# A change to a kernel

A Trainium2 kernel in raw Bass. Each change is traced through the code before it is run; then its result is given, and at the end why.

## The inputs

From the reference program:

~~~python
kernel_name = 'mk_metaformer_d2_conv_nchw2048_r4_70dbf0'
~~~

The reference program's inputs, by name, type and shape:

~~~text
x: float32 [4, 512, 16, 16]
L0_conv_w1: float32 [64, 512]
L0_conv_b1: float32 [64]
L0_conv_w2: float32 [64, 512]
L0_conv_b2: float32 [64]
L0_conv_w3: float32 [512, 512]
L0_conv_b3: float32 [512]
L0_conv_alpha: float32 [1]
L0_ffn_ln_weight: float32 [512]
L0_ffn_router_weight: float32 [512, 16]
L0_ffn_gate_up_proj: float32 [16, 512, 2048]
L0_ffn_down_proj: float32 [16, 1024, 512]
L0_ffn_shared_gate_w: float32 [512, 1024]
L0_ffn_shared_up_w: float32 [512, 1024]
L0_ffn_shared_down_w: float32 [1024, 512]
L1_conv_W: float32 [512, 512, 9, 1]
L1_conv_b: float32 [512]
L1_ffn_w1: float32 [1408, 512]
L1_ffn_w2: float32 [1408, 512]
L1_ffn_w3: float32 [512, 1408]
~~~

## The kernel

This version passes the check below. Parts that the changes do not touch are left out, as marked.

~~~python
from contextlib import ExitStack
import numpy as np
import concourse.bass as bass
from concourse import mybir
from concourse.alu_op_type import AluOpType as ALU
FP32 = mybir.dt.float32
BF16 = mybir.dt.bfloat16
U32 = mybir.dt.uint32
F16 = mybir.dt.float16
F8 = mybir.dt.float8e4
ACT = mybir.ActivationFunctionType
AX = mybir.AxisListType
P = 128
BATCH, C, IMH, IMW = 4, 512, 16, 16
SP = IMH * IMW
TOK = BATCH * SP
NT = TOK // P
KC = C // P
D = 64
EXPERTS, TOPK = 16, 4
FF = 1024
CAP = 320
MAX_ROUNDS = -(-TOK // CAP)
ROUND_SLOTS = EXPERTS * CAP
SLOTS = MAX_ROUNDS * ROUND_SLOTS
UNIT_COLS = -(-CAP // P)
SLOT_COLS = (MAX_ROUNDS * EXPERTS + 1) * UNIT_COLS
NARROW = 2 * P
# ... lines 29 to 33 left out
GROUP = 4
ABS_PARTS = 4
ABS_TILES = 4
FH = FF // P
PIECE = 2048
PIECES = 6
RING = 3
HALF = TOK // 2
DOWN_K = 4
# ... lines 43 to 48 stand in the diff
    v, cols = gu_view(piece), slice(j * 256, (j + 1) * 256)
    return [(v[:, :, 0, :], gate[:, :, cols]), (v[:, :, 1, :], up[:, :, cols])]
def shared_sources(io):
    return (io["sgate"].rearrange("(k p) f -> p k f", p=P), io["sup"].rearrange("(k p) f -> p k f", p=P),
# ... lines 53 to 55 left out
    V, n = nc.vector, out.shape[-1]
# ... lines 57 to 64 left out
def attention_and_routing(nc, io, keep):
    ctx = ExitStack()
    with ctx:
        def sb(name, shape, dt=FP32):
            return ctx.enter_context(nc.sbuf_tensor(name, shape, dt))
        def bank(name):
            return ctx.enter_context(nc.psum_tensor(name, [P, 512], FP32))
        def sem(name):
            return ctx.enter_context(nc.semaphore(name))
        raw = keep["raw"]
        x_cm = raw[:, :, :].rearrange("p a (k t) -> p (a k) t", k=KC // 2)
        x_tm = keep["x_tm"]
        xn_tm = sb("xn_tm", [P, NT, C])
        xn_cm = sb("xn_cm", [P, KC, TOK])
        w12 = sb("w12", [P, KC, 2 * D])
        w3 = sb("w3", [P, KC, C])
        b12 = sb("b12", [D, 2])
        b3 = sb("b3", [P, C])
        part = sb("part", [P, C])
        alpha = sb("alpha", [P, 1])
        lnw = sb("lnw", [P, C])
        router = sb("router", [P, KC, EXPERTS])
# ... lines 87 to 92 left out
        psum_row = sb("psum_row", [P, NT])
        gain = sb("gain", [P, NT])
        prob_t = sb("prob_t", [P, 2, SP])
        stats1 = sb("stats1", [P, NT, 6])
# ... lines 97 to 105 stand in the diff
        top_at = sb("top_at", [P, NT, 8], U32)
        top_at_f = sb("top_at_f", [P, NT, TOPK])
        elog = sb("elog", [P, NT, EXPERTS])
        esum = sb("esum", [P, NT])
        resum = sb("resum", [P, NT])
        etop = sb("etop", [P, NT, TOPK])
        expert_ids = sb("expert_ids", [P, EXPERTS])
        onehot = sb("onehot", [P, TOPK, NT, EXPERTS])
        mask = sb("mask", [P, NT, EXPERTS])
        before = sb("before", [P, NT, EXPERTS])
        totals = sb("totals", [P, NT, EXPERTS])
        run = sb("run", [P, NT + 1, EXPERTS])
        wraps = sb("wraps", [P, MAX_ROUNDS, NT, EXPERTS])
        slot_e = sb("slot_e", [P, NT, EXPERTS])
        base = sb("base", [P, EXPERTS])
        picked = sb("picked", [P, TOPK, NT, EXPERTS])
# ... lines 122 to 124 left out
        room = sb("room", [P, MAX_ROUNDS, EXPERTS])
# ... lines 126 to 132 left out
        ternary, inv_ws = keep["ternary"], keep["inv_ws"]
        ident = keep["ident"]
        aff, slots, rounds = keep["aff"], keep["slots"], keep["rounds"]
        token_ids, narrow, places = keep["token_ids"], keep["narrow"], keep["places"]
# ... lines 137 to 142 left out
        x_in = [sem(f"x_in{n}") for n in range(BATCH)]
# ... lines 144 to 169 left out
        zn_ready = sem("zn_ready")
        zn_turned = sem("zn_turned")
        zn_cm_ready = sem("zn_cm_ready")
        routed = sem("routed")
        shifted_ready = sem("shifted_ready")
# ... lines 175 to 187 stand in the diff
        def _(sp):
            for n in range(BATCH):
                sp.dma_start(x_cm[:, :, n * SP:(n + 1) * SP],
                             io["x"][n].rearrange("(k p) h w -> p k (h w)", p=P)).then_inc(x_in[n], 16)
            sp.wait_ge(w_in, 9 * 16)
            for i, name in enumerate(("f1", "f2", "f3")):
                sp.dma_start(weights[:, i, :].rearrange("p (k m) -> p k m", m=io[name].shape[1]),
                             io[name].rearrange("(k p) m -> p k m", p=P)).then_inc(last_in[i], 16)
            sp.wait_ge(x_turned, NT)
# ... lines 197 to 206 stand in the diff
            pool.memset(ident[:, :], 0.0).then_inc(pool_step, 1)
            pool.memset(ones[:, :], 1.0).then_inc(pool_step, 1)
            pool.wait_ge(pool_step, 2)
            pool.affine_select(out=ident[:, :], in_=ident[:, :], compare_op=ALU.not_equal, fill=1.0,
# ... lines 211 to 213 left out
            pool.iota(expert_ids[:, :], pattern=[[1, EXPERTS]], base=0, channel_multiplier=0,
                      allow_small_or_imprecise_dtypes=True).then_inc(const_ready, 1)
            pool.iota(base[:, :], pattern=[[CAP, EXPERTS]], base=0, channel_multiplier=0,
# ... lines 217 to 228 left out
        def _(act):
# ... lines 230 to 234 left out
            act.dma_start(b3[:, :], io["b3"].rearrange("(a b) -> a b", a=1).to_broadcast([P, C])).then_inc(w_in, 16)
            act.dma_start(alpha[:, :], io["alpha"].rearrange("(a b) -> a b", a=1).to_broadcast([P, 1])).then_inc(w_in, 16)
            act.dma_start(lnw[:, :], io["lnw"].rearrange("(a b) -> a b", a=1).to_broadcast([P, C])).then_inc(w_in, 16)
            act.dma_start(router[:, :, :], io["router"].rearrange("(k p) m -> p k m", p=P)).then_inc(w_in, 16)
            for t in range(NT):
                act.wait_ge(x_turned, t + 1)
                nc.scalar.copy(x_tm[:, t, :], pa[t % 2][:, :]).then_inc(x_kept, 1)
            def xn_copy(t):
                act.wait_ge(xn_turned, t + 1)
                nc.scalar.copy(xn_cm[:, :, t * P:(t + 1) * P],
# ... lines 245 to 258 left out
            def sum_abs(j):
                i, part = divmod(j, ABS_PARTS)
                n = KC * W1 // ABS_PARTS
                if part == 0:
# ... lines 263 to 265 left out
                nc.scalar.activation(abs_w[:, 0:n], weights[:, i, part * n:(part + 1) * n], ACT.Abs,
                                     accum_out=abs_part[:, i, part:part + 1]).then_inc(abs_ready, 1)
# ... lines 268 to 270 left out
            def zn_copy(t):
# ... lines 272 to 274 left out
                nc.scalar.copy(zn_cm[:, t % 2, :, :],
# ... lines 276 to 281 left out
            for s in range(NT):
# ... lines 283 to 294 left out
                nc.scalar.copy(prob_t[:, s % 2, :], pt[:, 0:SP]).then_inc(prob_t_ready, 1)
# ... lines 296 to 309 left out
        def _(pe):
            pe.wait_ge(const_ready, 2)
            for t in range(NT):
                if t % 2 == 0:
                    pe.wait_ge(x_in[t // 2], 16)
                if t >= 2:
                    pe.wait_ge(x_kept, t - 1)
                for k in range(KC):
                    mm = nc.tensor.transpose(pa[t % 2][:, k * P:(k + 1) * P], x_cm[:, k, t * P:(t + 1) * P],
                                             ident[:, :])
                mm.then_inc(x_turned, 1)
            def turn_xn(t):
# ... lines 322 to 324 left out
                for k in range(KC):
                    mm = nc.tensor.transpose(pb[t % 2][:, k * P:(k + 1) * P], xn_tm[:, t, k * P:(k + 1) * P],
                                             ident[:, :])
# ... lines 328 to 370 left out
            def turn_zn(t):
                pe.wait_ge(zn_ready, t + 1)
# ... lines 373 to 424 left out
        def _(dve):
# ... lines 426 to 435 left out
            def normalise(tiles):
# ... lines 437 to 445 left out
                for t in tiles:
                    V.tensor_scalar(xn_tm[:, t, :], x_tm[:, t, :], mv[:, t, 0:1], rstd[:, t:t + 1],
                                    ALU.subtract, ALU.mult).then_inc(xn_ready, 1)
# ... lines 449 to 452 left out
            def add_assembly(s):
# ... lines 454 to 456 left out
                link(V.tensor_tensor(part[:, :], pa[s % 2][:, :], b3[:, :], ALU.add))
                V.scalar_tensor_tensor(x_tm[:, s, :], part[:, :], 0.0, x_tm[:, s, :],
# ... lines 459 to 468 left out
            def make_tokens(tiles):
                t0, t1 = tiles[0], tiles[-1] + 1
                settle()
                for t in tiles:
# ... lines 473 to 475 left out
                for i, t in enumerate(tiles):
                    step(V.tensor_scalar(zn(t), x_tm[:, t, :], mv1[:, t, 0:1], rstd1[:, t:t + 1],
                                         ALU.subtract, ALU.mult))
                    if i:
                        weigh(tiles[i - 1], steps[0] - 1)
                weigh(tiles[-1], steps[0])
            def weigh(t, made):
                dve.wait_ge(dve_step, made)
                V.tensor_tensor(zn(t), zn(t), lnw[:, :], ALU.mult).then_inc(zn_ready, 1)
# ... lines 485 to 492 left out
            for s in range(NT):
# ... lines 494 to 501 left out
                if s == GROUP:
                    dve.wait_ge(abs_summed, 1)
                    link(V.tensor_scalar(inv_ws[:, :], abs_all[:, :], 1.0 / (C * W1), QEPS, ALU.mult, ALU.max))
                    V.reciprocal(w_scale[:, :], inv_ws[:, :]).then_inc(scale_ready, 1)
                    make_tokens(FIRST)
                if s == GROUP + 1:
                    dve.wait_ge(scale_ready, 1)
                    link(V.tensor_scalar(weights[:, 2, :], weights[:, 2, :], w_scale[:, 2:3], ROUND, ALU.mult, ALU.add))
                if s == GROUP + 2:
# ... lines 511 to 517 left out
            link(V.tensor_copy(logits[:, :, :], pe_[:, 0:NT * EXPERTS].rearrange("p (t e) -> p t e", e=EXPERTS)))
# ... lines 519 to 524 left out
            V.tensor_tensor(elog[:, :, :], logits[:, :, :], best.to_broadcast([P, NT, EXPERTS]), ALU.subtract).then_inc(shifted_ready, 1)
            V.tensor_tensor(etop[:, :, :], top[:, :, 0:TOPK], best.to_broadcast([P, NT, TOPK]), ALU.subtract).then_inc(shifted_ready, 1)
            settle()
            link(V.tensor_copy(top_at_f[:, :, :], top_at[:, :, 0:TOPK]))
            for k in range(TOPK):
                step(V.tensor_tensor(onehot[:, k, :, :],
                                     top_at_f[:, :, k:k + 1].to_broadcast([P, NT, EXPERTS]),
                                     expert_ids[:, :].rearrange("p (o e) -> p o e", o=1).to_broadcast([P, NT, EXPERTS]),
# ... lines 533 to 544 left out
            link(V.tensor_copy(totals[:, :, :], ps[:, P:2 * P].rearrange("p (t e) -> p t e", e=EXPERTS)))
            for t in range(NT):
                link(V.tensor_tensor(run[:, t + 1, :], run[:, t, :], totals[:, t, :], ALU.add))
            link(V.tensor_tensor(before[:, :, :], ps[:, 0:P].rearrange("p (t e) -> p t e", e=EXPERTS),
                                 run[:, 0:NT, :], ALU.add))
            step(V.tensor_tensor(slot_e[:, :, :], before[:, :, :],
                                 base[:, :].rearrange("p (o e) -> p o e", o=1).to_broadcast([P, NT, EXPERTS]), ALU.add))
            for r in range(1, MAX_ROUNDS):
                step(V.tensor_scalar(wraps[:, r, :, :], before[:, :, :], float(r * CAP), float(ROUND_SLOTS - CAP),
# ... lines 554 to 563 left out
            for r in range(MAX_ROUNDS):
                step(V.tensor_scalar(room[:, r, :], run[:, NT, :], float(r * CAP + NARROW), None, ALU.is_le))
# ... lines 566 to 569 left out
            for r in range(1, MAX_ROUNDS):
                step(V.tensor_scalar(most2[:, r:r + 1], most[:, :], float(r * CAP), None, ALU.is_gt))
# ... lines 572 to 574 left out
THIRD = CAP - 2 * P
def tiles_of(n):
    return [min(P, n - j * P) for j in range(-(-n // P))]
def experts(nc, io, keep):
    ctx = ExitStack()
    with ctx:
        def sb(name, shape, dt=FP32):
            return ctx.enter_context(nc.sbuf_tensor(name, shape, dt))
        def bank(name):
            return ctx.enter_context(nc.psum_tensor(name, [P, 512], FP32))
        def sem(name):
            return ctx.enter_context(nc.semaphore(name))
        x_tm, ident, rounds, narrow = keep["x_tm"], keep["ident"], keep["rounds"], keep["narrow"]
        aff, slots, token_ids, places = keep["aff"], keep["slots"], keep["token_ids"], keep["places"]
        raw_last = sb("raw_last", [P, PIECE])
        raw = [keep["raw"][:, 0, :], keep["raw"][:, 1, :], raw_last[:, :]]
        w_hi = sb("w_hi", [P, RING, PIECE], F16)
        w_lo = sb("w_lo", [P, RING, PIECE], F16)
        rows = keep["rows"]
        slot_ids = sb("slot_ids", [P, UNIT_COLS], U32)
        lists = sb("lists", [P, SLOT_COLS], U32)
        place16 = sb("place16", [P, SLOT_COLS], F16)
        at_int = sb("at_int", [P, 2, NT * TOPK], U32)
# ... lines 598 to 605 stand in the diff
        h_lo = sb("h_lo", [P, FH, HALF], F16)
        y_sb = sb("y_sb", [P, 3, C])
        third = sb("third", [P, KC, THIRD])
        got = sb("got", [P, BACK_RING, C])
        conv, bias = got[:, 0:KC, :], got[0:1, KC, :]
        conv_hi, conv_lo = keep["conv_hi"], keep["conv_lo"]
        bias_hi, bias_lo = keep["bias_hi"], keep["bias_lo"]
        mv, rstd = keep["scan_mv"], keep["scan_rstd"]
# ... lines 614 to 618 left out
        turn_ps = [gate_ps[0], up_ps[0], gate_ps[1], up_ps[1]]
        third_ps = y_ps[2][:, 0:KC * THIRD].rearrange("p (k n) -> p k n", k=KC)
        raw_in = [sem(f"raw_in{j}") for j in range(RING)]
# ... lines 622 to 628 stand in the diff
        ids_ready = sem("ids_ready")
        rows_in = sem("rows_in")
        rows_turned = sem("rows_turned")
        x_hi_ready = sem("x_hi_ready")
        x_lo_ready = sem("x_lo_ready")
        gu_summed = sem("gu_summed")
# ... lines 635 to 637 left out
        h_ready = sem("h_ready")
# ... lines 639 to 647 left out
        conv_hi_ready = sem("conv_hi_ready")
        dve_step = sem("dve_step2")
        block = ctx.enter_context(nc.Block())
# ... lines 651 to 656 stand in the diff
            return piece.rearrange("p (k c) -> p k c", k=DOWN_K)
        def rounds_of(eng):
            return eng.value_load(rounds[0:1, 0:1], min_val=1, max_val=MAX_ROUNDS)
        @block.sync
        def _(sp):
            def load(U, j, sources):
                slot = j % RING
                sp.wait_ge(split_ready, U * (2 * PIECES) + (2 * j + 2))
                for dst, src in sources:
                    sp.dma_start(dst, src).then_inc(raw_in[slot], 16)
            def pieces(U, gate, up, down, first, last):
                for j in range(first, last):
                    if j < 4:
                        load(U, j, gate_up_piece(raw[j % RING], j, gate, up))
                    else:
# ... lines 672 to 677 stand in the diff
            pieces(0, *shared, 2, PIECES)
            sp.dma_start(conv, io["conv_w"].rearrange("(k p) m -> p k m", p=P)).then_inc(conv_in, 16)
            sp.dma_start(bias, io["conv_b"].rearrange("(a b) -> a b", a=1)).then_inc(conv_in, 16)
            n = rounds_of(sp)
            with sp.Fori(0, n) as r:
# ... lines 683 to 705 stand in the diff
                base = u * CAP
                pool.dma_start(io["slot_y"][bass.ds(base, 2 * P), :].rearrange("(j p) c -> p j c", p=P),
                               y_sb[:, 0:2, :]).then_inc(y_out, 16)
                pool.dma_start(io["slot_y"][bass.ds(base + 2 * P, CAP - 2 * P), :],
                               y_sb[0:CAP - 2 * P, 2, :]).then_inc(y_out, 16)
                pool.wait_ge(y_out, u * 32 + 32)
                pool.sem_inc(y_free, 1)
            def bring_back(source):
                for i in range(NT * TOPK):
                    k, t = divmod(i, NT)
                    if i >= BACK_RING:
                        pool.wait_ge(added, i - BACK_RING + 1)
                    pool.indirect_dma_start(
# ... lines 719 to 724 stand in the diff
            with pool.Fori(0, n * EXPERTS) as u:
                gather(u + 1)
                store(u)
            pool.wait_ge(rows_in, n * (EXPERTS * 48) + 48)
            pool.nop(nofuse=True)
# ... lines 730 to 734 left out
        def _(act):
            S = nc.scalar
            def hi(U, j, part):
                act.wait_ge(raw_in[j % RING], (U * (PIECES // RING) + j // RING) * 32 + 32)
                if j == 0:
                    act.wait_ge(gu_summed, U * FH)
                elif j == 1:
                    act.wait_ge(half_summed, U)
                elif j == 2:
                    act.wait_ge(y_summed, U)
                else:
                    act.wait_ge(gu_summed, U * FH + 2 * (j - 2))
                c = slice(part * PIECE // 2, (part + 1) * PIECE // 2)
                S.mul(w_hi[:, j % RING, c], raw[j % RING][:, c], W_SCALE).then_inc(hi_ready, 1)
            def hidden(U, m, n):
                act.wait_ge(gu_summed, U * FH + m + 1)
                S.activation(gated[:, m % 2, 0:n], gate_ps[m % 2][:, 0:n], ACT.Silu, scale=1.0 / W_SCALE).then_inc(silu_ready, 1)
                act.wait_ge(hid_ready, U * FH + m + 1 + 2)
                S.copy(h_hi[:, m, 0:n], hid[:, m % 2, 0:n]).then_inc(h_hi_ready, 1)
            def turn(i, n):
                for k in range(KC):
                    act.wait_ge(rows_turned, i * KC + k + 1)
                    S.copy(x_hi[:, k, 0:n], turn_ps[k][:, 0:n]).then_inc(x_hi_ready, 1)
            def take(u):
                act.wait_ge(y_summed, u + 2)
                act.wait_ge(y_free, u + 1)
                for j in range(2):
                    S.mul(y_sb[:, j, :], y_ps[j][:, :], 1.0 / W_SCALE)
                S.copy(y_sb[0:THIRD, 2, :], y_ps[3][0:THIRD, :]).then_inc(y_taken, 1)
# ... lines 764 to 795 stand in the diff
            V = nc.vector
            done = [0]
            def step(ins):
# ... lines 799 to 804 left out
            def lo(U, j, part):
                dve.wait_ge(hi_ready, U * (2 * PIECES) + (2 * j + part + 1))
                c = slice(part * PIECE // 2, (part + 1) * PIECE // 2)
                V.scalar_tensor_tensor(w_lo[:, j % RING, c], raw[j % RING][:, c], W_SCALE, w_hi[:, j % RING, c],
                                       ALU.mult, ALU.subtract).then_inc(split_ready, 1)
            def hidden(U, m, n):
                dve.wait_ge(silu_ready, U * FH + m + 1)
                V.scalar_tensor_tensor(hid[:, m % 2, 0:n], up_ps[m % 2][:, 0:n], 1.0 / W_SCALE, gated[:, m % 2, 0:n],
                                       ALU.mult, ALU.mult).then_inc(hid_ready, 1)
                dve.wait_ge(h_hi_ready, U * FH + m + 1)
                V.tensor_tensor(h_lo[:, m, 0:n], hid[:, m % 2, 0:n], h_hi[:, m, 0:n],
                                ALU.subtract).then_inc(h_ready, 1)
            def turn(i, n):
                for k in range(KC):
                    dve.wait_ge(x_hi_ready, i * KC + k + 1)
                    V.tensor_tensor(x_lo[:, k, 0:n], turn_ps[k][:, 0:n], x_hi[:, k, 0:n],
                                    ALU.subtract).then_inc(x_lo_ready, 1)
            def add_shared():
                dve.wait_ge(y_summed, 1)
                for t in range(len(SHARED)):
                    last = V.scalar_tensor_tensor(x_tm[:, t, :], y_ps[t][:, :], 1.0 / W_SCALE, x_tm[:, t, :], ALU.mult, ALU.add)
                last.then_inc(y_taken, 1)
            def unit(U, n, beside):
                for j in range(4):
                    for part in range(2):
                        hidden(U, 2 * j + part, n)
                        beside(2 * j + part)
                        lo(U, j + 2, part)
# ... lines 833 to 843 left out
            def find_places():
# ... lines 845 to 847 left out
                link(V.tensor_scalar(at[:, 1, :], at[:, 0, :], 1.0 / CAP, 0.5 / CAP - 0.5, ALU.mult, ALU.add))
                link(V.tensor_scalar(at[:, 1, :], at[:, 1, :], ROUND, None, ALU.add))
                link(V.tensor_scalar(at[:, 1, :], at[:, 1, :], -ROUND, None, ALU.add))
                link(V.scalar_tensor_tensor(at[:, 0, :], at[:, 1, :], float(UNIT_COLS * P - CAP), at[:, 0, :],
# ... lines 852 to 856 left out
            def mark(first, last):
                for i in range(first, last):
                    V.tensor_scalar(at_row[:, i, :], place16[:, 0:P], at[:, 0, i:i + 1], None, ALU.is_equal)
                    ins = V.tensor_scalar(at_col[:, i, :], place16[:, :], at[:, 1, i:i + 1],
                                          token_ids[:, i // TOPK:i // TOPK + 1], ALU.is_equal, ALU.mult)
                ins.then_inc(placed, 1)
# ... lines 863 to 868 stand in the diff
            dve.sem_inc(split_ready, 2 * RING)
            dve.sem_inc(hid_ready, 2)
            for j, part in FIRST_HALVES:
                if (j, part) == (1, 0):
                    turn(0, HALF)
                lo(0, j, part)
            find_places()
            mark(0, MARK)
            unit(0, HALF, beside_first)
            dve.wait_ge(conv_hi_ready, 2)
            link(V.tensor_tensor(conv, conv, conv_hi[:, :, :], ALU.subtract))
# ... lines 880 to 897 stand in the diff
            dve.wait_ge(added, NT * TOPK)
            for t in range(len(SHARED)):
                step(V.bn_stats(st[:, t, :], x_tm[:, t, :]))
            for j in range(len(SHARED)):
                t = len(SHARED) + j
                dve.wait_ge(y_summed, last + (j + 1))
# ... lines 904 to 907 left out
                step(V.bn_aggr(mv[:, t, :], st[:, t, :]))
            dve.wait_ge(dve_step, done[0])
            rsqrt(nc, link, rstd[:, :], mv[:, :, 1], 1.0, LN_C_EPS, scratch)
# ... lines 911 to 920 stand in the diff
                T.matmul(out, hi_a, lo_b, start=False, stop=False, **flags)
                return T.matmul(out, lo_a, hi_b, start=False, stop=last, **flags)
            def add_third(m, hi_w, lo_w):
                c = slice(2 * P, CAP)
                for o in range(KC):
                    oc = slice(o * P, (o + 1) * P)
                    mm = three(third_ps[:, o, :], hi_w[:, m % DOWN_K, oc], lo_w[:, m % DOWN_K, oc], h_hi[:, m, c], h_lo[:, m, c],
                               m == 0 and o == 0, m == FH - 1, skip_group_check=True)
                return mm
            def sum_lists(part):
                pe.wait_ge(placed, part + 1)
                for i in range(part * MARK, (part + 1) * MARK):
                    mm = T.matmul(y_ps[3][:, 0:SLOT_COLS], at_row[:, i, :], at_col[:, i, :], start=(i == 0),
# ... lines 934 to 940 stand in the diff
                    pe.wait_ge(split_ready, U * (2 * PIECES) + 2 * (j + 1 + RING))
                    hi_w, lo_w = gu_view(w_hi[:, j % RING, :]), gu_view(w_lo[:, j % RING, :])
                    for i in range(2):
                        m = 2 * j + i
                        pe.wait_ge(hid_ready, U * FH + m + 1)
                        for g, ps in enumerate((gate_ps[i], up_ps[i])):
                            for k in range(KC):
                                c = slice(i * P, (i + 1) * P)
                                mm = three(ps[:, 0:n], hi_w[:, k, g, c], lo_w[:, k, g, c], x_hi[:, k, 0:n], x_lo[:, k, 0:n],
                                           k == 0, k == KC - 1)
                        mm.then_inc(gu_summed, 1)
                        if beside:
                            beside(m)
                for d in range(2):
                    j = 4 + d
                    pe.wait_ge(split_ready, U * (2 * PIECES) + 2 * (j + 1 + RING))
                    if d == 0 and not (isinstance(U, int) and U == 0):
                        pe.wait_ge(y_taken, U)
                    elif d == 0:
# ... lines 960 to 1017 stand in the diff
    with ctx:
        def sb(name, shape, dt=FP32):
            return ctx.enter_context(nc.sbuf_tensor(name, shape, dt))
        def bank(name):
            return ctx.enter_context(nc.psum_tensor(name, [P, 512], FP32))
        def sem(name):
            return ctx.enter_context(nc.semaphore(name))
        x_tm, ident, state = keep["x_tm"], keep["ident"], keep["state"]
        conv_hi, conv_lo = keep["conv_hi"], keep["conv_lo"]
        bias_hi, bias_lo = keep["bias_hi"], keep["bias_lo"]
        mv, rstd = keep["scan_mv"], keep["scan_rstd"]
        ones_row = sb("ones_row", [1, SIDE], F16)
        low_row = sb("low_row", [1, SIDE], F16)
        row_hi = sb("row_hi", [P, KC, SIDE], F16)
        row_hi_low = sb("row_hi_low", [P, KC, SIDE], F16)
        row_lo = sb("row_lo", [P, KC, SIDE], F16)
        xc = sb("xc", [P, NT, C])
        step_ps = [[bank(f"step_ps{a}{b}") for b in range(2)] for a in range(2)]
        turn_ps = [bank(f"turn2_ps{a}") for a in range(4)]
# ... lines 1037 to 1060 left out
        def _(act):
            S = nc.scalar
            for t in range(NT):
                n, h = t // 2, (t % 2) * IMH // 2
                act.wait_ge(xc_turned, t + 1)
                S.copy(state[:, h:h + IMH // 2, :, n, :].rearrange("p h k w -> p k h w"),
                       turn_ps[t % 4][:, :].rearrange("p (k h w) -> p k h w", k=KC, w=IMW)).then_inc(state_ready, 1)
            def low(s):
                for g in range(2):
                    k = slice(2 * g, 2 * g + 2)
                    act.wait_ge(hi_made, 2 * s + g + 3)
                    act.nop(nofuse=True)
                    S.mul(row_hi_low[:, k, :], row_hi[:, k, :], 1.0 / LOW_SCALE).then_inc(hi_low_made, 1)
# ... lines 1074 to 1076 left out
        def _(pe):
            T = nc.tensor
            for t in range(NT):
# ... lines 1080 to 1082 left out
                for k in range(KC):
                    mm = T.transpose(turn_ps[t % 4][:, k * P:(k + 1) * P], xc[:, t, k * P:(k + 1) * P], ident[:, :])
                mm.then_inc(xc_turned, 1)
            pe.wait_ge(ones_ready, 2)
            def one(s, new, parity):
                def out(m):
                    return step_ps[parity][m // 2][:, (m % 2) * SIDE:(m % 2 + 1) * SIDE]
                def products(weights, row, k, m, **flags):
                    return T.matmul(out(m), weights[:, k, m * P:(m + 1) * P], row[:, k, :], skip_group_check=True,
                                    start=False, **flags)
                pe.wait_ge(added, 2 * s + 1)
                for m in range(KC):
                    T.matmul(out(m), bias_hi[:, m * P:(m + 1) * P], ones_row[:, :], start=(m % 2 == 0), stop=False,
                             skip_group_check=True)
                    T.matmul(out(m), bias_lo[:, m * P:(m + 1) * P], low_row[:, :], start=False, stop=False,
# ... lines 1098 to 1120 left out
        def _(dve):
            V = nc.vector
            dve.sem_inc(added, 3)
            def centre(t):
                V.tensor_scalar(xc[:, t, :], x_tm[:, t, :], mv[:, t, 0:1], rstd[:, t:t + 1],
                                ALU.subtract, ALU.mult).then_inc(xc_ready, 1)
# ... lines 1127 to 1129 left out
            def chunks(new, g):
                k = slice(2 * g, 2 * g + 2)
                row = state[:, new, k, :, :].rearrange("p k n w -> p k (n w)") if isinstance(new, int) else \
                    state[:, bass.ds(new, 1), k, :, :].rearrange("p o k n w -> p (o k) (n w)")
                return k, row
            for g in range(2):
# ... lines 1136 to 1138 left out
                V.tensor_tensor(row_lo[:, k, :], row, row_hi[:, k, :], ALU.subtract).then_inc(lo_made, 1)
            def one(s, new, parity):
# ... lines 1141 to 1145 left out
                for g in range(2):
# ... lines 1147 to 1149 left out
                    dve.nop(nofuse=True)
                    add(g, row_hi[:, k, :]).then_inc(hi_made, 1)
                for g in range(2):
                    k, row = chunks(new, g)
                    dve.wait_ge(hi_made, 2 * s + 4)
                    dve.nop(nofuse=True)
                    add(g, None).then_inc(added, 1)
                for g in range(2):
                    k, row = chunks(new, g)
                    dve.wait_ge(added, 2 * s + g + 4)
                    dve.nop(nofuse=True)
                    V.tensor_tensor(row_lo[:, k, :], row, row_hi[:, k, :], ALU.subtract).then_inc(lo_made, 1)
            steps(dve, one)
def ternary_ffn(nc, io, keep):
    ctx = ExitStack()
    with ctx:
        def sb(name, shape, dt=FP32):
            return ctx.enter_context(nc.sbuf_tensor(name, shape, dt))
        def bank(name):
            return ctx.enter_context(nc.psum_tensor(name, [P, 512], FP32))
        def sem(name):
            return ctx.enter_context(nc.semaphore(name))
        x_tm, ident, state = keep["x_tm"], keep["ident"], keep["state"]
# ... lines 1173 to 1197 left out
        z_ready = [sem("z_even_ready"), sem("z_odd_ready")]
# ... lines 1199 to 1203 left out
        gu_summed = sem("gu3_summed")
        silu_ready = sem("silu3_ready")
        h_ready = sem("h3_ready")
# ... lines 1207 to 1238 left out
        def _(sp):
            for n in range(BATCH):
                sp.wait_ge(out_ready, 2 * n + 2)
                sp.dma_start(io["out"][n].rearrange("(k p) h w -> p k (h w)", p=P),
                             out_cm[:, :, n * SP:(n + 1) * SP]).then_inc(out_sent, 16)
            sp.wait_ge(out_sent, 16 * BATCH)
        @block.gpsimd
        def _(pool):
            pool.wait_ge(rstd_ready, 1)
            for t in range(1, NT, 2):
                nc.gpsimd.tensor_scalar(z[:, t, :], x_tm[:, t, :], col(RSTD, t), col(SHIFT, t),
                                        ALU.mult, ALU.add).then_inc(z_ready[1], 1)
# ... lines 1251 to 1253 left out
        def _(act):
            S = nc.scalar
# ... lines 1256 to 1259 left out
            S.copy(ident_b[:, :], ident[:, :]).then_inc(ident_ready, 1)
            act.wait_ge(rstd_ready, 1)
            for t in range(0, NT, 2):
                S.activation(z[:, t, :], x_tm[:, t, :], ACT.Identity, bias=col(SHIFT, t),
                             scale=col(RSTD, t)).then_inc(z_ready[0], 1)
            act.wait_ge(q_scale_ready, 1)
            for t in ACT_ZR:
                S.activation(z[:, t, :], z[:, t, :], ACT.Copy, bias=ROUND, scale=col(Q, t)).then_inc(zr_ready[0], 1)
            def q_copy(t):
                act.wait_ge(q_turned, t + 1)
                S.copy(q_cm[:, t, :, :], half(ht_ps[t % 2]).rearrange("p (k m) -> p k m", k=KC)).then_inc(q_cm_ready, 1)
            def square(t):
                act.wait_ge(h_ready, 3 * t + 3)
                if t:
                    act.wait_ge(hsq_ready, t)
                S.activation(hsq[:, :], h[:, t % 4, :], ACT.Square, accum_out=col(HSS, t)).then_inc(hsq_ready, 1)
            def h_round(t):
                act.wait_ge(hscale_ready, t // 2 + 1)
                S.activation(h[:, t % 4, :], h[:, t % 4, :], ACT.Copy, bias=ROUND, scale=col(HQ, t)).then_inc(hr_ready, 1)
            def h_copy(t):
# ... lines 1280 to 1282 left out
                S.copy(h_cm[:, t % 2, 0:8, :], half(ht_ps[0], 1024).rearrange("p (k m) -> p k m", k=8)).then_inc(h_cm_ready, 1)
                S.copy(h_cm[:, t % 2, 8:W3, :], half(ht_ps[1], 384).rearrange("p (k m) -> p k m", k=3)).then_inc(h_cm_ready, 1)
            def out_copy(t):
                act.wait_ge(x4_turned, t + 1)
                S.copy(out_cm[:, :, t * P:(t + 1) * P], x_ps[:, :].rearrange("p (k m) -> p k m", k=KC)).then_inc(out_ready, 1)
            q_copy(0)
            q_copy(1)
            for t in range(NT):
                for i, (c, n) in enumerate(PARTS):
                    g = 3 * t + i
                    act.wait_ge(gu_summed, g + 1)
                    if g >= 2:
                        act.wait_ge(h_ready, g - 1)
# ... lines 1296 to 1322 left out
        def _(pe):
            T = nc.tensor
# ... lines 1325 to 1359 left out
            def turn_out(t):
# ... lines 1361 to 1363 left out
                for k in range(KC):
                    mm = T.transpose(x_ps[:, k * P:(k + 1) * P], x_tm[:, t, k * P:(k + 1) * P], ident[:, :])
# ... lines 1366 to 1368 left out
            for t in range(NT):
                pe.wait_ge(q_cm_ready, t + 1)
                for i, (c, n) in enumerate(PARTS):
                    g = 3 * t + i
                    if g >= 2:
                        pe.wait_ge(h_ready, g - 1)
                    for w, ps in ((w1, gu_ps[2 * (g % 2)]), (w2, gu_ps[2 * (g % 2) + 1])):
                        for k in range(KC):
                            mm = T.matmul(ps[:, 0:n], q_cm[:, t, k, :], w[:, k, c:c + n],
                                          start=(k == 0), stop=(k == KC - 1))
                    mm.then_inc(gu_summed, 1)
                    if t % 2 and t >= 3 and i == 0:
                        turn_h(t - 3)
                for j in TURN_AFTER.get(t, ()):
# ... lines 1383 to 1400 left out
        def _(dve):
# ... lines 1402 to 1420 left out
            def z_max(t):
                dve.wait_ge(z_ready[t % 2], t // 2 + 1)
                step(V.tensor_reduce(col(ZMAX, t), z[:, t, :], AX.X, ALU.max, apply_absolute_value=True))
            def q_scales(part):
                t0, t1 = part * HALF_TILES, (part + 1) * HALF_TILES
# ... lines 1426 to 1436 left out
            def h_max(t):
                dve.wait_ge(h_ready, 3 * t + 3)
# ... lines 1439 to 1470 left out
            for t in range(NT):
                for i, (c, n) in enumerate(PARTS):
                    g = 3 * t + i
                    dve.wait_ge(silu_ready, g + 1)
                    V.scalar_tensor_tensor(h[:, t % 4, c:c + n], gu_ps[2 * (g % 2) + 1][:, 0:n], col(U_SCALE, t),
                                           silu[:, g % 2, 0:n], ALU.mult, ALU.mult).then_inc(h_ready, 1)
# ... lines 1477 to 1480 left out
                for j in QUANT_AFTER.get(t, ()):
# ... lines 1482 to 1497 left out
def program(nc, io):
    with ExitStack() as ctx:
        def sb(name, shape, dt=FP32):
            return ctx.enter_context(nc.sbuf_tensor(name, shape, dt))
        keep = {
            "x_tm": sb("x_tm", [P, NT, C]),
            "ident": sb("ident", [P, P]),
            "aff": sb("aff", [P, NT, TOPK]),
            "slots": sb("slots", [P, NT, TOPK], U32),
            "rounds": sb("rounds", [P, 1], U32),
# ... lines 1508 to 1514 stand in the diff
        }
        attention_and_routing(nc, io, keep)
        keep["conv_hi"] = sb("conv_hi", [P, KC, C], F16)
        keep["conv_lo"] = sb("conv_lo", [P, KC, C], F16)
        keep["bias_hi"] = sb("bias_hi", [1, C], F16)
        keep["bias_lo"] = sb("bias_lo", [1, C], F16)
        keep["scan_mv"] = sb("scan_mv", [P, NT, 2])
        keep["scan_rstd"] = sb("scan_rstd", [P, NT])
        experts(nc, io, keep)
        keep["state"] = sb("state", [P, IMH, KC, BATCH, IMW])
        scan(nc, io, keep)
        ternary_ffn(nc, io, keep)
def kernel(**inputs):
# ... lines 1528 to 1531 left out
    host = {
        "x": a["x"],
        "w1t": a["L0_conv_w1"].T, "w2t": a["L0_conv_w2"].T, "w3t": a["L0_conv_w3"].T,
        "b1": a["L0_conv_b1"], "b2": a["L0_conv_b2"], "b3": a["L0_conv_b3"], "alpha": a["L0_conv_alpha"],
        "lnw": a["L0_ffn_ln_weight"], "router": a["L0_ffn_router_weight"],
        "gate_up": a["L0_ffn_gate_up_proj"], "down": a["L0_ffn_down_proj"],
        "sgate": a["L0_ffn_shared_gate_w"], "sup": a["L0_ffn_shared_up_w"], "sdown": a["L0_ffn_shared_down_w"],
        "conv_w": a["L1_conv_W"][:, :, 4, 0].T, "conv_b": a["L1_conv_b"],
        "f1": a["L1_ffn_w1"].T, "f2": a["L1_ffn_w2"].T, "f3": a["L1_ffn_w3"].T,
# ... lines 1541 to 1547 stand in the diff
    r = run_bass_kernel_spmd(nc, [{f"in_{k}": v for k, v in host.items()}], core_ids=[0])
    return r.results[0]["out"]
~~~

## The check

Each version is built for the chip and then run in the instruction-level simulator with its race detector on. The run must end, and the outputs must be finite and agree with the reference within bounds. A version can fail by a data race, a semaphore race, a deadlock, NaN or inf, wrong values, a read of memory that it has not written, or a refusal by the build. The simulator fills memory that was never written with NaN and refuses most reads of bytes that still belong to an earlier tile.

## Change 1, to the kernel above

~~~diff
--- before.py
+++ after.py
@@ -43,6 +43,7 @@
 LOW_SCALE = 256.0
 W_SCALE = 64.0
 BACK_RING = 8
+Z_RING = 4
 def gu_view(piece):
     return piece.rearrange("p (k g c) -> p k g c", k=KC, g=2)
 def gate_up_piece(piece, j, gate, up):
@@ -97,9 +98,8 @@
         mv1 = sb("mv1", [P, NT, 2])
         rstd1 = sb("rstd1", [P, NT])
         scratch = sb("scratch", [P, 2 * GROUP])
-        zn_first = keep["rows"]
-        zn_rest = sb("zn_rest", [P, NT - GROUP, C])
-        abs_w = zn_rest[:, 0:2, :].rearrange("p t c -> p (t c)").bitcast(BF16)
+        rows = keep["rows"]
+        abs_w = rows[:, GROUP:GROUP + 2, :].rearrange("p t c -> p (t c)").bitcast(BF16)
         zn_cm = sb("zn_cm", [P, 2, KC, P])
         logits = sb("logits", [P, NT, EXPERTS])
         top = sb("top", [P, NT, 8])
@@ -175,13 +175,12 @@
         elog_ready = sem("elog_ready")
         mask_ready = sem("mask_ready")
         counted = sem("counted")
-        zn_out = sem("zn_out")
         first_in = sem("first_in")
         dve_step = sem("dve_step")
         block = ctx.enter_context(nc.Block())
         FIRST, REST = range(GROUP), range(GROUP, NT)
         def zn(t):
-            return zn_first[:, t, :] if t < GROUP else zn_rest[:, t - GROUP, :]
+            return rows[:, t, :]
         def zn_bank(t):
             return pg if t < GROUP else (pa[0], pa[1], pb[0], pt)[t - GROUP]
         @block.sync
@@ -197,10 +196,6 @@
             for j in range(2):
                 for dst, src in gate_up_piece(raw[:, j, :], j, *shared_sources(io)[0:2]):
                     sp.dma_start(dst, src).then_inc(first_in, 16)
-            for t in range(NT):
-                sp.wait_ge(zn_ready, t + 1)
-                sp.dma_start(io["tokens"][t * P:(t + 1) * P, :], zn(t)).then_inc(zn_out, 16)
-            sp.wait_ge(zn_out, 16 * NT)
             sp.wait_ge(first_in, 4 * 16)
         @block.gpsimd
         def _(pool):
@@ -598,8 +593,10 @@
         at = sb("at", [P, 2, NT * TOPK])
         at_row = sb("at_row", [P, NT * TOPK, P], F16)
         at_col = sb("at_col", [P, NT * TOPK, SLOT_COLS], F16)
-        x_hi = sb("x_hi", [P, KC, HALF], F16)
-        x_lo = sb("x_lo", [P, KC, HALF], F16)
+        z16 = sb("z16", [P, Z_RING, 2, C], F16)
+        rows16 = sb("rows16", [P, UNIT_COLS, 2 * C], F16)
+        x16 = sb("x16", [P, 2 * KC, HALF], F16)
+        x_hi, x_lo = x16[:, 0:KC, :], x16[:, KC:2 * KC, :]
         gated = sb("gated", [P, 2, HALF])
         hid = sb("hid", [P, 2, HALF])
         h_hi = sb("h_hi", [P, FH, HALF], F16)
@@ -622,7 +619,10 @@
         hi_ready = sem("hi_ready")
         split_ready = sem("split_ready")
         half_summed = sem("half_summed")
-        shared_in = sem("shared_in")
+        z_hi_ready = sem("z_hi_ready")
+        z_ready = sem("z_ready")
+        tokens_out = [sem(f"tokens_out{j}") for j in range(Z_RING)]
+        x_in = sem("x_in")
         listed = sem("listed")
         placed = sem("placed")
         list_summed = sem("list_summed")
@@ -651,6 +651,7 @@
         ROUTED = tiles_of(CAP)
         SHARED = tiles_of(HALF)
         MARKS = 4
+        SPLIT_BESIDE = {3: (0, 1), 4: (2, 3), 5: (4, 5), 6: (6, 7)}
         MARK = NT * TOPK // MARKS
         FIRST_HALVES = [(j, part) for j in range(2) for part in range(2)]
         def down_view(piece):
@@ -672,6 +673,8 @@
                         v = down_view(raw[j % RING])
                         k = (j - 4) * DOWN_K
                         load(U, j, [(v[:, 0:2, :], down[:, k:k + 2, :]), (v[:, 2:4, :], down[:, k + 2:k + 4, :])])
+            def turn_rows(j, source, w):
+                sp.dma_start(x16[:, :, j * P:j * P + w], source, transpose=True).then_inc(x_in, 16)
             shared = shared_sources(io)
             for j in range(2):
                 sp.sem_inc(raw_in[j], 32)
@@ -683,23 +686,34 @@
                 with sp.Fori(0, EXPERTS) as e:
                     gu = io["gate_up"][bass.ds(e, 1), :, :].rearrange("o (k p) f -> p (o k) f", p=P)
                     dn = io["down"][bass.ds(e, 1), :, :].rearrange("o (k p) c -> p (o k) c", p=P)
-                    pieces(r * EXPERTS + e + 1, gu[:, :, 0:FF], gu[:, :, FF:2 * FF], dn, 0, PIECES)
+                    U = r * EXPERTS + e + 1
+                    sources = (gu[:, :, 0:FF], gu[:, :, FF:2 * FF], dn)
+                    pieces(U, *sources, 0, RING)
+                    sp.wait_ge(gu_summed, U * FH)
+                    sp.nop(nofuse=True)
+                    sp.wait_ge(rows_in, U * (16 * len(ROUTED)))
+                    sp.nop(nofuse=True)
+                    for j, w in enumerate(ROUTED):
+                        turn_rows(j, rows16[0:w, j, :], w)
+                    pieces(U, *sources, RING, PIECES)
             last = n * EXPERTS + 1
             pieces(last, *shared, 0, RING)
-            sp.wait_ge(rows_turned, (last + 1) * KC)
-            sp.dma_start(rows[:, :, :], io["tokens"][HALF:TOK, :].rearrange("(j p) c -> p j c", p=P)).then_inc(shared_in, 16)
+            sp.wait_ge(gu_summed, last * FH)
+            sp.nop(nofuse=True)
+            for j, w in enumerate(SHARED):
+                turn_rows(j, io["tokens"][HALF + j * P:HALF + (j + 1) * P, :], w)
             pieces(last, *shared, RING, PIECES)
         @block.gpsimd
         def _(pool):
             def gather(u):
-                pool.wait_ge(rows_turned, (u + 1) * KC)
+                pool.wait_ge(x_in, u * (16 * len(ROUTED)))
                 pool.nop(nofuse=True)
                 nc.gpsimd.tensor_copy(slot_ids[:, :], lists[:, bass.ds(u * UNIT_COLS, UNIT_COLS)]).then_inc(ids_ready, 1)
                 pool.wait_ge(ids_ready, u + 1)
                 pool.nop(nofuse=True)
                 for j, w in enumerate(ROUTED):
                     pool.indirect_dma_start(
-                        out=rows[0:w, j, :], out_offset=None, in_=io["tokens"],
+                        out=rows16[0:w, j, :], out_offset=None, in_=io["tokens"],
                         in_offset=bass.IndirectOffsetOnAxis(ap=slot_ids[0:w, j:j + 1], axis=0)).then_inc(rows_in, 16)
             def store(u):
                 pool.wait_ge(y_taken, u + 2)
@@ -719,6 +733,12 @@
                         out=got[:, i % BACK_RING, :], out_offset=None, in_=source,
                         in_offset=bass.IndirectOffsetOnAxis(ap=slots[:, t, k:k + 1], axis=0)).then_inc(got_in[i % BACK_RING], 16)
             pool.sem_inc(y_free, 1)
+            for t in range(NT):
+                pool.wait_ge(z_ready, t + 1)
+                pool.dma_start(io["tokens"][t * P:(t + 1) * P, :],
+                               z16[:, t % Z_RING, :, :].rearrange("p h c -> p (h c)")).then_inc(tokens_out[t % Z_RING], 16)
+            for j in range(Z_RING):
+                pool.wait_ge(tokens_out[j], 16 * (NT // Z_RING))
             pool.wait_ge(listed, 1)
             gather(0)
             n = rounds_of(pool)
@@ -764,32 +784,35 @@
             def take_third(u):
                 act.wait_ge(third_summed, u + 1)
                 S.mul(third[:, :, :], third_ps, 1.0 / W_SCALE).then_inc(third_ready, 1)
-            def unit(U, n):
+            def z_high(t):
+                if t >= Z_RING:
+                    act.wait_ge(tokens_out[t % Z_RING], 16 * (t // Z_RING))
+                S.copy(z16[:, t % Z_RING, 0, :], rows[:, t, :]).then_inc(z_hi_ready, 1)
+            def unit(U, n, beside=None):
                 for j in range(4):
                     for part in range(2):
                         hidden(U, 2 * j + part, n)
                         hi(U, j + 2, part)
+                        if beside:
+                            beside(2 * j + part)
             for j, part in FIRST_HALVES:
                 if (j, part) == (1, 0):
                     turn(0, HALF)
                 hi(0, j, part)
-            unit(0, HALF)
+            unit(0, HALF, lambda m: [z_high(t) for t in SPLIT_BESIDE.get(m, ())])
             act.wait_ge(conv_in, 32)
             S.copy(conv_hi[:, :, :], conv).then_inc(conv_hi_ready, 1)
             S.copy(bias_hi[:, :], bias).then_inc(conv_hi_ready, 1)
-            turn(1, CAP)
             for j, part in FIRST_HALVES:
                 hi(1, j, part)
             n = rounds_of(act)
             with act.Fori(0, n * EXPERTS) as u:
                 unit(u + 1, CAP)
-                turn(u + 2, CAP)
                 take_third(u)
                 for j, part in FIRST_HALVES:
                     hi(u + 2, j, part)
                 take(u)
             last = n * EXPERTS + 1
-            turn(last + 1, HALF)
             unit(last, HALF)
         @block.vector
         def _(dve):
@@ -863,6 +886,10 @@
             def beside_first(m):
                 if m < MARKS - 1:
                     mark((m + 1) * MARK, (m + 2) * MARK)
+                for t in SPLIT_BESIDE.get(m, ()):
+                    dve.wait_ge(z_hi_ready, t + 1)
+                    V.tensor_tensor(z16[:, t % Z_RING, 1, :], rows[:, t, :], z16[:, t % Z_RING, 0, :],
+                                    ALU.subtract).then_inc(z_ready, 1)
                 if m == MARKS:
                     dve.wait_ge(list_summed, 1)
                     V.tensor_copy(lists[:, :], y_ps[3][:, 0:SLOT_COLS]).then_inc(listed, 1)
@@ -880,18 +907,15 @@
             link(V.tensor_tensor(bias, bias, bias_hi[:, :], ALU.subtract))
             V.tensor_scalar(conv_lo[:, :, :], conv, LOW_SCALE, None, ALU.mult)
             V.tensor_scalar(bias_lo[:, :], bias, LOW_SCALE, None, ALU.mult)
-            turn(1, CAP)
             for j, part in FIRST_HALVES:
                 lo(1, j, part)
             add_shared()
             n = rounds_of(dve)
             with dve.Fori(0, n * EXPERTS) as u:
                 unit(u + 1, CAP, lambda m: None)
-                turn(u + 2, CAP)
                 for j, part in FIRST_HALVES:
                     lo(u + 2, j, part)
             last = n * EXPERTS + 1
-            turn(last + 1, HALF)
             unit(last, HALF, beside_last)
             for i in range(3 * (FH - 1), NT * TOPK):
                 add_back(i)
@@ -911,10 +935,10 @@
         @block.tensor
         def _(pe):
             T = nc.tensor
-            def turn(tiles):
+            def turn_first():
                 for k in range(KC):
-                    for j, w in enumerate(tiles):
-                        mm = T.transpose(turn_ps[k][:, j * P:j * P + w], rows[0:w, j, k * P:(k + 1) * P], ident[0:w, 0:w])
+                    for j in range(len(SHARED)):
+                        mm = T.transpose(turn_ps[k][:, j * P:(j + 1) * P], rows[:, j, k * P:(k + 1) * P], ident[:, :])
                     mm.then_inc(rows_turned, 1)
             def three(out, hi_a, lo_a, hi_b, lo_b, first, last, **flags):
                 T.matmul(out, hi_a, hi_b, start=first, stop=False, **flags)
@@ -934,7 +958,7 @@
                                   stop=(i == NT * TOPK - 1))
                 if part == MARKS - 1:
                     mm.then_inc(list_summed, 1)
-            def unit(U, tiles, next_rows, beside=None):
+            def unit(U, tiles, beside=None, last_unit=False):
                 n = sum(tiles)
                 wide = tiles[-1] < P
                 for j in range(4):
@@ -960,58 +984,50 @@
                         pe.wait_ge(listed, 1)
                     hi_w, lo_w = down_view(w_hi[:, j % RING, :]), down_view(w_lo[:, j % RING, :])
                     steps = [(k, i) for k in range(DOWN_K) for i in range(len(tiles)) if tiles[i] == P]
-                    if d == 1 and next_rows and not (isinstance(U, int) and U == 0):
+                    if d == 1 and not last_unit and not (isinstance(U, int) and U == 0):
                         if wide:
                             for m in range(DOWN_K, FH):
                                 mm = add_third(m, hi_w, lo_w)
                             mm.then_inc(third_summed, 1)
                         else:
                             pe.sem_inc(third_summed, 1)
-                    if d == 1 and not next_rows:
+                    if d == 1 and last_unit:
                         steps = [(k, i) for i in range(len(tiles)) for k in range(DOWN_K)]
                         pe.wait_ge(h_ready, U * FH + FH)
                     for k, i in steps:
                         m, w = d * DOWN_K + k, tiles[i]
                         c = slice(i * P, i * P + w)
-                        if i == 0 and (d == 0 or next_rows):
+                        if i == 0 and not (d == 1 and last_unit):
                             pe.wait_ge(h_ready, U * FH + m + 1)
                         mm = three(y_ps[i][0:w, :], h_hi[:, m, c], h_lo[:, m, c], hi_w[:, k, :], lo_w[:, k, :],
                                    m == 0, m == FH - 1)
                         if wide and d == 0 and i == 1:
                             mm = add_third(m, hi_w, lo_w)
-                        if k == DOWN_K - 1 and d == 1 and not next_rows:
+                        if k == DOWN_K - 1 and d == 1 and last_unit:
                             mm.then_inc(y_summed, 1)
                     if d == 0:
                         mm.then_inc(half_summed, 1)
-                        pe.wait_ge(h_ready, U * FH + FH)
-                        if next_rows:
-                            pe.wait_ge(*next_rows)
-                            turn(ROUTED)
-                    elif next_rows:
+                    elif not last_unit:
                         if wide:
                             pe.wait_ge(third_ready, U)
                             pe.nop(nofuse=True)
                             for o in range(KC):
                                 mm = T.transpose(y_ps[3][0:THIRD, o * P:(o + 1) * P], third[:, o, :], ident[:, :])
                         mm.then_inc(y_summed, 1)
-            turn(SHARED)
+            turn_first()
             pe.wait_ge(x_lo_ready, KC)
-            unit(0, SHARED, (rows_in, 16 * len(ROUTED)), lambda m: sum_lists(m - 1) if 1 <= m <= MARKS else None)
+            unit(0, SHARED, lambda m: sum_lists(m - 1) if 1 <= m <= MARKS else None)
             n = rounds_of(pe)
             with pe.Fori(0, n * EXPERTS) as u:
-                pe.wait_ge(x_lo_ready, (u + 2) * KC)
+                pe.wait_ge(x_in, (u + 1) * (16 * len(ROUTED)))
                 few = pe.value_load(narrow[0:1, bass.ds(u, 1)], min_val=0, max_val=1)
-                next_rows = (rows_in, (u + 2) * (16 * len(ROUTED)))
                 with pe.If(few > 0):
-                    unit(u + 1, tiles_of(NARROW), next_rows)
+                    unit(u + 1, tiles_of(NARROW))
                 with pe.Else():
-                    unit(u + 1, ROUTED, next_rows)
+                    unit(u + 1, ROUTED)
             last = n * EXPERTS + 1
-            pe.wait_ge(x_lo_ready, (last + 1) * KC)
-            pe.wait_ge(shared_in, 16)
-            turn(SHARED)
-            pe.wait_ge(x_lo_ready, (last + 2) * KC)
-            unit(last, SHARED, None)
+            pe.wait_ge(x_in, n * (EXPERTS * 16 * len(ROUTED)) + 16 * len(SHARED))
+            unit(last, SHARED, last_unit=True)
 SIDE = BATCH * IMW
 def scan(nc, io, keep):
     ctx = ExitStack()
@@ -1508,7 +1524,7 @@
             "narrow": sb("narrow", [P, MAX_ROUNDS * EXPERTS], U32),
             "token_ids": sb("token_ids", [P, NT]),
             "places": sb("places", [P, SLOT_COLS]),
-            "rows": sb("rows", [P, GROUP, C]),
+            "rows": sb("rows", [P, NT, C]),
             "raw": sb("raw", [P, 2, PIECE]),
             "ternary": sb("ternary", [P, 3, KC * W1], F8),
             "inv_ws": sb("inv_ws", [P, 3]),
@@ -1541,7 +1557,7 @@
     }
     host = {k: np.ascontiguousarray(v) for k, v in host.items()}
     io = {k: nc.dram_tensor(f"in_{k}", v.shape, FP32, kind="ExternalInput").ap() for k, v in host.items()}
-    io["tokens"] = nc.dram_tensor("tokens", (TOK, C), FP32, kind="Internal").ap()
+    io["tokens"] = nc.dram_tensor("tokens", (TOK, 2 * C), F16, kind="Internal").ap()
     io["slot_y"] = nc.dram_tensor("slot_y", (SLOTS, C), FP32, kind="Internal").ap()
     io["out"] = nc.dram_tensor("out", a["x"].shape, FP32, kind="ExternalOutput").ap()
     program(nc, io)
~~~

### Trace

1. Hunks in order.
 - `Z_RING = 4` is added.
 - Attention: `zn_first`/`zn_rest` become `rows` with NT=8 tiles, and `abs_w` aliases `rows[:, 4:6]`. `zn_out` and SP's stores of `tokens` go.
 - Experts buffers: `z16`, `rows16` and `x16` are new; `x_hi`/`x_lo` become halves of `x16`.
 - Semaphores: `z_hi_ready`, `z_ready`, `tokens_out[4]` and `x_in` are new; `shared_in` goes.
 - SP gains transposing DMAs per unit and for the last unit.
 - Pool: `gather` waits on `x_in` and fills `rows16`; Pool stores `tokens`.
 - ACT and DVE lose `turn` except for unit 0, and split `zn` in `beside`.
 - PE: `turn_first`, no later turns, and the wait `h_ready, U * FH + FH` after d=0 is removed.
 - Program: `rows` is [P, 8, C]; `tokens` is F16 (1024, 1024).

2. `rows` and `abs_w`. Are 4 KiB of `rows[:, 4:6]` still safe as scratch? ACT's abs writes come before `abs_summed`. Tiles 0..3 are made at `s == GROUP`, after `dve.wait_ge(abs_summed, 1)`, and tiles 4, 5 belong to `REST`. The offset in the old `zn_rest` was also tiles 4, 5, so the alias set is the same. `rows` is written by `zn(t)` in the first phase and then only read: `turn_first` reads tiles 0..3, `z_high` and DVE read all eight. The gathers now write `rows16`, so no writer remains in experts.

3. Ring `z16`. At m=3, ACT does t=0,1; at 4: 2,3; at 5: 4,5; at 6: 6,7. DVE waits `z_hi_ready, t + 1` and writes the low half, then Pool waits `z_ready, t + 1` and stores. At t=4 ACT waits `tokens_out[0]` ≥ 16, the store of t=0. That store followed DVE's read of slot 0, so both halves are free. At t=7 it is `tokens_out[3]` ≥ 16. Each slot has its own semaphore and its second store cannot begin before that wait, so counts do not mix. Pool's final wait is 16*2=32 on each slot.
 Can ACT and DVE block each other here? DVE at m=3 waits for ACT, which first does `hidden(0,3)` and `hi(0,3,1)`. The latter needs piece 3, whose load needs `split_ready` 8 = 6 initial + 2 splits, already done. At m=6, piece 5 needs 12, six splits, done at m=1. ACT does not wait on the DVE split of the same m, and Pool's store loop comes before its wait for `listed`. No cycle.

4. Gather and transpose. Unit U=1: SP waits `gu_summed` ≥ 8 (PE has finished reading `x16` for unit 0) and `rows_in` ≥ 48 (`gather(0)`). Three transposes raise `x_in` to 48; PE waits `(u + 1) * 48` = 48. `gather(1)` waits `x_in` ≥ 48, so `rows16` and `slot_ids` are free. Middle U=5: `gu_summed` 40, `rows_in` 240 from `gather(4)`, `x_in` 240, then `gather(5)`. Last with n rounds of 16: the extra `gather(16n)` needs 768n, which unit 16n supplies; the shared transposes add 64, and PE waits `n * 768 + 64`. Several DMAs share a semaphore, but every wait is on the full total of its batch, and the next batch starts only after consumers pass that total. The warning about early fills from a later DMA does not apply.

5. Could gather-before-store deadlock? In trip u Pool waits `x_in (u+1)*48`, which needs `gather(u)` from the previous trip and PE's gate/up sums of unit u. PE's down sums of unit u wait `y_taken` u, which is `take(u-2)`; that needs `y_free` from `store(u-3)`, an earlier trip. SP loads pieces 0..2 before its wait on `gu_summed`, so the ACT and DVE splits at the end of the previous unit have their input; pieces 3..5 follow the transposes, which need only earlier units. The chain descends; no cycle.

6. The removed `h_ready, U * FH + FH`. For d=1 and `wide`, `add_third(m)` for m=4..7 reads `h_hi`/`h_lo` before the `h_ready` waits in the step loop. Is anything left that orders them? At d=1 PE waits `split_ready` ≥ U*12 + 2*(5+1+3) = U*12+18. With 6 initial that is 12(U+1) splits, so `lo(U,5,1)` is complete. DVE issues it after `hidden(U, 7)`, whose last instruction writes `h_lo[:, 7]` and which waited for ACT's `h_hi_ready`. VectorE's queue is strict FIFO in the Trainium skill's PSUM page. The VectorE page warns that the drain is not a visibility fence for a dependent op issued without a semaphore. Here the reader waits on an increment made at completion of a later, full-size instruction on the same queue, the same pattern as `ins.then_inc(placed, 1)`. The reads are covered.
 That wait also protected the banks aliased as `turn_ps`. Now the next gate/up write at m=0 waits `hid_ready` ≥ U*8+1, which with 2 initial means m=6 of the previous unit has read parity 0. PSUM is covered.

7. Transpose operands. `rows16[0:w, j, :]` is [w, 1024] F16 with w = 128, 128, 64; the destination is [128, 8, w]. Column k*128+p lands in partition p, block k: blocks 0..3 the high half, 4..7 the low half, matching `x_hi`/`x_lo`. The DMA page asks for HWDGE, 2-byte dtype, a partition count that is a multiple of 16 and 32-byte alignment in SBUF. Issue is from SP, F16, 64 is a multiple of 16, and column offsets 0, 256, 512 bytes keep alignment relative to the base. The base depends on the allocator, after tensors such as the 390-byte `place16`; not visible. All transposes are on SP's one stream, so the corruption of two streams does not arise; Pool's gathers do not transpose. Acceptance of a three-dimensional destination by the builder is also not shown.

8. DRAM `tokens`. The shared transposes read rows 512..1023. Pool waited all `tokens_out` before `gather(0)`, and SP waited `rows_in` before its first transpose; `min_val=1` guarantees a trip. Ordered. The stores are F16 to F16, no cast.

9. Space in experts, bytes per partition. Keep: `x_tm`, `rows`, `raw` 49152; small ones 1852; `ternary` 12*W1, 16896 at W1=1408 (W1's definition is left out); conv and scan 10336. Sum 78236. Experts: `raw_last`, `w_hi`, `w_lo` 32768; small 1694; `at_row`, `at_col` 20672; `z16`, `rows16`, `x16` 22528; `gated`, `hid` 8192; `h_hi`, `h_lo` 16384; `y_sb`, `third` 7168; `got` 16384. Sum 125790. Total 204026 against about 208 KiB, leaving about 8.6 KiB for the few unseen small tensors. Attention is net unchanged: +8 KiB `rows`, −8 KiB `zn_rest`.

10. Values: the same F16 high part and F16 remainder as before, only stored and transposed as bits, so accuracy is unchanged.

11. Weighing: no race, cycle or value fault was found. The riskiest new access is `add_third` at d=1 reading `h_lo` without the removed wait, closed by `pe.wait_ge(split_ready, U * (2 * PIECES) + 2 * (j + 1 + RING))`. What remains is the build's acceptance of the transposing DMA (base alignment, three-dimensional destination). The forecast is a pass.

Verdict before the run: it passes the check (chance of passing: 75 in 100).

### Result

The version passed the check. It also gave the right result on a Trainium2 chip.

## Why change 1 passed

A near version failed with a semaphore race:

~~~text
SemaphoreRace: Activation (I-1618) waits for semaphore $150 tokens_out >= 16, which can be met by Pool (I-1203) (incremented it to 16) and also by Pool (I-1209) (incremented it to 64): on hardware the wait may pass after either.
~~~

From that version to this one:

~~~diff
--- before.py
+++ after.py
@@ -622,5 +622,5 @@
         z_hi_ready = sem("z_hi_ready")
         z_ready = sem("z_ready")
-        tokens_out = sem("tokens_out")
+        tokens_out = [sem(f"tokens_out{j}") for j in range(Z_RING)]
         x_in = sem("x_in")
         listed = sem("listed")
@@ -691,4 +691,5 @@
                     pieces(U, *sources, 0, RING)
                     sp.wait_ge(gu_summed, U * FH)
+                    sp.nop(nofuse=True)
                     sp.wait_ge(rows_in, U * (16 * len(ROUTED)))
                     sp.nop(nofuse=True)
@@ -736,6 +737,7 @@
                 pool.wait_ge(z_ready, t + 1)
                 pool.dma_start(io["tokens"][t * P:(t + 1) * P, :],
-                               z16[:, t % Z_RING, :, :].rearrange("p h c -> p (h c)")).then_inc(tokens_out, 16)
-            pool.wait_ge(tokens_out, 16 * NT)
+                               z16[:, t % Z_RING, :, :].rearrange("p h c -> p (h c)")).then_inc(tokens_out[t % Z_RING], 16)
+            for j in range(Z_RING):
+                pool.wait_ge(tokens_out[j], 16 * (NT // Z_RING))
             pool.wait_ge(listed, 1)
             gather(0)
@@ -785,5 +787,5 @@
             def z_high(t):
                 if t >= Z_RING:
-                    act.wait_ge(tokens_out, 16 * (t - Z_RING + 1))
+                    act.wait_ge(tokens_out[t % Z_RING], 16 * (t // Z_RING))
                 S.copy(z16[:, t % Z_RING, 0, :], rows[:, t, :]).then_inc(z_hi_ready, 1)
             def unit(U, n, beside=None):
~~~

The riskiest place is reuse of the `z16` ring. At t=4 ACT overwrites slot 0, which Pool's store of t=0 reads. The passing line is `act.wait_ge(tokens_out[t % Z_RING], 16 * (t // Z_RING))`: slot 0's semaphore reaches 16 only from the store of t=0. Its next increments come from the store of t=4. That store waits for `z_ready` 5, DVE's split behind that waits for `z_hi_ready` 5, and ACT posts that only after this wait. So no other store can meet it.

The near version had one `tokens_out` and waited for `16 * (t - Z_RING + 1)`, which is 16 at t=4. Stores 0 to 3 each add 16 and nothing makes one wait for another, so the total may reach 64 before ACT waits. The message names this: the wait for 16 can be met by Pool I-1203 (to 16) and by I-1209 (to 64), likely the stores of t=0 and t=3.

The deciding rule comes from the message and from the Trainium skill's DMA page: a DMA's 16 engines finish independently, so parts of later DMAs can fill the count before an earlier one has landed; one semaphore per in-flight slot. Pool's final waits ask 16 * (8 // 4) = 32 on each slot, its full total.

The trace in hindsight. Step 3 decided it: "Each slot has its own semaphore and its second store cannot begin before that wait". The near version lacked the first half of that: its slots shared one semaphore.

Step 4 is false in "the next batch starts only after consumers pass that total" for the last batch: SP issues the shared transposes after `gu_summed` and without a wait on `rows_in`, so PE has passed 768n but Pool's wait in `gather(16n)` need not have. This is harmless, since PE's pass shows that the 768n had already arrived.

The counts 204026 bytes and `split_ready` U*12+18 recompute. Step 9 took W1=1408 from left-out lines, and step 2 leaned on partly left-out `sum_abs` lines. The result settles step 7's doubts: the build accepted the transpose's destination and alignment, and the chip gave the right result.

To carry over. When a store ring has several DMAs in flight, check that every increment which a wait on a slot does not count is ordered behind that wait or behind the increments that it counts.
